# A change to a kernel

A Trainium2 kernel in raw Bass. Each change is traced through the code before it is run; then its result is given, and at the end why.

## The inputs

From the reference program:

~~~python
kernel_name = 'mk_audio_tower_d2_tok_audfeat2048_r4_163c24'
~~~

The reference program's inputs, by name, type and shape:

~~~text
x: float32 [64, 375, 64]
L0_tok_W: float32 [1024, 512]
L0_tok_b: float32 [512]
L0_tok_g1: float32 [1024]
L0_tok_b1: float32 [1024]
L0_tok_g2: float32 [512]
L0_tok_b2: float32 [512]
L0_attn_Wq: float32 [512, 2048]
L0_attn_Wk: float32 [512, 1024]
L0_attn_Wv: float32 [512, 1024]
L0_attn_Wg: float32 [512, 8]
L0_attn_Wc: float32 [2048, 512]
L0_attn_bc: float32 [512]
L0_ffn_gate_w: float32 [16, 512]
L0_ffn_expert_bias: float32 [16]
L0_ffn_w_gate: float32 [16, 256, 512]
L0_ffn_w_up: float32 [16, 256, 512]
L0_ffn_w_down: float32 [16, 512, 256]
L0_ffn_sw_gate: float32 [256, 512]
L0_ffn_sw_up: float32 [256, 512]
L0_ffn_sw_down: float32 [512, 256]
L1_attn_Wq: float32 [512, 512]
L1_attn_Wk: float32 [512, 128]
L1_attn_Wv: float32 [512, 128]
L1_attn_Wo: float32 [512, 512]
L1_ffn_w_gate: float32 [2048, 512]
L1_ffn_w_up: float32 [2048, 512]
L1_ffn_w_down: float32 [512, 2048]
~~~

## The kernel

This version passes the check below. Parts that the changes do not touch are left out, as marked.

~~~python
from contextlib import ExitStack
import numpy as np
import concourse.bass as bass
from concourse import mybir
P = 128
SEQS, SL = 64, 23
T = SEQS * SL
NT = (T + P - 1) // P
TP = NT * P
AT = 4 * SL
CW = 4 * AT
CH = T // CW
DIN, D = 1024, 512
KI, KD = DIN // P, D // P
HEADS, REP, DH = 8, 2, 128
EXP = 16
FI = 256
TOPK = 4
G4, J4, HD = 4, 4, 32
# ... lines 20 to 31 left out
AX = mybir.AxisListType
# ... lines 33 to 37 left out
class Order:
    def __init__(self, eng, sem):
        self.eng, self.sem, self.at, self.n = eng, sem, 0, 0
# ... lines 41 to 44 left out
    def enter(self, i, per):
        self.base, self.per = self.at + self.n, per
        self.at, self.n = self.base + i * per, 0
# ... lines 48 to 50 left out
def pipeline(eng, n, steps, order=None, ordered=0, turns=2, after=None):
# ... lines 52 to 57 left out
    for t in range(first):
        turn(t)
        if after and t in after:
            after[t]()
    with eng.Fori(0, (n - first) // turns) as i:
        if order:
            order.enter(i, turns * ordered)
# ... lines 65 to 70 left out
    for t in range(n, n + lags):
        turn(t)
        if after and t in after:
            after[t]()
def build(nc, t, out):
    ctx = ExitStack()
    with ctx:
        def sb(name, shape, dt=F32):
            return ctx.enter_context(nc.sbuf_tensor(name, shape, dt))
        def sem(name):
            return ctx.enter_context(nc.semaphore(name))
# ... lines 82 to 88 left out
        ident = sb("ident", [P, P])
# ... lines 90 to 94 left out
        cosT = sb("cosT", [P, CW])
        sinT = sb("sinT", [P, CW])
        bcol = sb("bcol", [P, KD])
        ebias = sb("ebias", [P, EXP])
        gst = sb("gst", [P, KD, HEADS + EXP])
# ... lines 100 to 118 left out
        Sc = [big[:].rearrange("p a b -> p (a b)")[:, x * 16 * AT:(x + 1) * 16 * AT]
# ... lines 120 to 129 left out
        def phase(specs):
            with ExitStack() as c:
                return {n: c.enter_context(nc.sbuf_tensor(n, s, d)) for n, s, d in specs}
        A = phase([("xt", [P, 2, DIN], F32), ("xh", [P, 2, DIN], F32), ("g1", [P, KI], F32), ("g1s", [P, KI], F32),
                   ("b1", [P, KI], F32), ("b1b", [P, KI, P], F32), ("bst", [P, 6, 2, 6], F32), ("mv", [P, 6, 2], F32),
                   ("nb", [P, 6], F32), ("tb", [P, D], F32), ("g2", [P, D], F32), ("b2", [P, D], F32),
                   ("wt_hi", [P, KI, D], F16), ("wt_lo", [P, KI, D], F16), ("z", [P, 2, D], F32),
                   ("xT_hi", [P, 2, KI, P], F16), ("xT_lo", [P, 2, KI, P], F16)])
        B = phase([("lg", [P, HEADS, 16], F32), ("LG", [P, HEADS, 16], F32), ("lt", [P, 3, 128], F32),
                   ("lgh", [P, 16], F32), ("LGh", [P, 16], F32),
                   ("qk", [P, 3, CW], F32), ("v1", [P, 4, DH + 1], F32), ("Dg", [P, 4, AT], F32),
                   ("gt", [P, 4, AT], F32), ("E", [P, 4, AT], F32), ("sq", [P, 2, 2, REP, AT], F32),
                   ("a", [P, 2, 2, REP, AT], F32), ("rn", [P, 2, 2, REP], F32),
                   ("yn", [P, 2, 2, REP, DH], F32), ("yT_hi", [P, REP, CW], F16),
                   ("yT_lo", [P, REP, CW], F16),
                   ("rt", [P, 8, NT, EXP], F32), ("m8", [P, NT, 8], F32),
                   ("need", [P, NT], F32)])
        with ExitStack() as c:
            DG = {n: c.enter_context(nc.sbuf_tensor(n, s, d)) for n, s, d in [
                ("qw", [P, 3, 8192], BF16)]}
            Dm = phase([("sg", [P, 2, CW], F32), ("ht", [P, 2, CW], F32)])
            Fm = phase([("qraw", [P, 5, CW], F32), ("qs", [P, 5, CW], F32), ("qr", [P, 5, CW], F32),
                        ("V1", [P, 4, G4 * HD], F32), ("mx", [P, 4, 16], F32), ("rd", [P, 16], F32)])
            Gm = phase([("jk", [P, D], F32), ("ssq", [P, NT], F32), ("am", [P, NT], F32), ("sm", [P, 3, NT], F32),
                        ("qT", [P, KD, TP], BF16), ("dq", [P, NT], F32),
# ... lines 155 to 161 stand in the diff
        wa_in, wb_in = sem("wa_in"), sem("wb_in")
        wa_hi, wb_hi = sem("wa_hi"), sem("wb_hi")
        wa_lo, wb_lo = sem("wa_lo"), sem("wb_lo")
        wt_in, wt_hi, wt_lo = [sem("wt_in0"), sem("wt_in1")], sem("wt_hi"), sem("wt_lo")
        passed = sem("passed")
        rx_ask, rz_ask, rh_ask, rc_ask, re_ask, rf_ask, rq_ask, rg_ask = [sem(f"r{x}_ask") for x in "xzhcefqg"]
        rx_done, rz_done, rh_done, rc_done, re_done, rf_done, rq_done, rg_done = [sem(f"r{x}_done") for x in "xzhcefqg"]
        dve_o, act_o, pool_o = sem("dve_o"), sem("act_o"), sem("pool_o")
        gw_hi, gw_lo = sem("gw_hi"), sem("gw_lo")
        a_norm, a_tr, a_hi, a_lo = sem("a_norm"), sem("a_tr"), sem("a_hi"), sem("a_lo")
        a_sx, a_sz, a_zn, a_row, a_b1, a_tb, a_g1 = [sem(f"a_{x}") for x in ("sx", "sz", "zn", "row", "b1", "tb", "g1")]
        a_mm, a_h = sem("a_mm"), sem("a_h")
        ln_st, ln_nr, ln_tr, ln_bs = sem("ln_st"), sem("ln_nr"), sem("ln_tr"), sem("ln_bs")
        ln_hi, ln_lo = sem("ln_hi"), sem("ln_lo")
        g_mm, g_e1, g_ln, g_lg, g_cum = [sem(f"gate_{x}") for x in ("mm", "exp", "ln", "log", "cum")]
        b_pj, b_ev = sem("b_pj"), sem("b_ev")
        b_D, b_g, b_E = sem("b_D"), sem("b_g"), sem("b_E")
        b_sc, b_sq, b_a = sem("b_sc"), sem("b_sq"), sem("b_a")
        b_av, b_yn, b_yt, b_hi, b_lo = [sem(f"b_{x}") for x in ("av", "yn", "yt", "hi", "lo")]
        b_wc, b_acc = sem("b_wc"), sem("b_acc")
        big_set, acc_set = sem("big_set"), sem("acc_set")
# ... lines 183 to 187 left out
        pool_z = sem("pool_z")
        t_in, t_done = [sem("t_in0"), sem("t_in1")], sem("t_done")
        f_pj, f_ev, f_sh, f_cos, f_rope = [sem(f"f_{x}") for x in ("pj", "ev", "sh", "cos", "rope")]
        f_sc, f_mx, f_sb, f_ex, f_s, f_pt, f_pe = [sem(f"f_{x}") for x in ("sc", "mx", "sb", "ex", "s", "pt", "pe")]
        f_md = sem("f_md")
        f_av, f_hi, f_lo = [sem(f"f_{x}") for x in ("av", "hi", "lo")]
        w_mm, w_h, w_sq, w_q, w_tr, w_ev = [sem(f"w_{x}") for x in ("mm", "h", "sq", "q", "tr", "ev")]
        w_n, w_am, w_r, x_am = sem("w_n"), sem("w_am"), sem("w_r"), sem("x_am")
        x_gu, x_dq, x_sg, x_t, x_sq, x_q = [sem(f"x_{x}") for x in ("gu", "dq", "sg", "t", "sq", "q")]
        x_tr, x_ev, x_dn, x_og = [sem(f"x_{x}") for x in ("tr", "ev", "dn", "og")]
        out_st = [sem("out_st0"), sem("out_st1")]
        block = ctx.enter_context(nc.Block())
        @block.sync
        def _(sp):
            def unit_a(n):
                sp.dma_start(st_a[:], t["wa"][n]).then_inc(wa_in, 16)
            def unit_b(n):
                sp.dma_start(st_b[:], t["wb"][n]).then_inc(wb_in, 16)
            for p in range(2):
# ... lines 207 to 218 stand in the diff
            sp.dma_start(maskT[0:AT, :], t["maskT"]).then_inc(consts_in, 16)
            sp.dma_start(ebias[:], t["ebias"].rearrange("(a n) -> a n", a=1).broadcast_to([P, EXP])).then_inc(consts_in, 16)
            unit_b(0)
            with sp.Fori(0, NT // 2 - 1) as i:
                for p in range(2):
                    sp.wait_ge(a_norm, 2 * i + p + 1)
                    sp.dma_start(A["xt"][:, p, :], t["x"][2 * i + p + 2]).then_inc(x_in[p], 16)
            sp.wait_ge(wt_lo, 2)
            sp.wait_ge(a_tb, 2)
            unit_a(0)
            with sp.Fori(0, HEADS) as i:
                sp.wait_ge(q_abs, 3 * i + 1)
                for m in range(3):
                    sp.dma_start(wq_st[:, m, :], t["ffq"][m, i]).then_inc(q_in, 16)
                sp.wait_ge(wa_lo, i + 1)
                unit_a(i + 1)
                sp.wait_ge(wb_lo, i + 1)
                unit_b(i + 1)
            with sp.Fori(HEADS, UNITS - 1) as i:
                sp.wait_ge(wa_lo, i + 1)
                unit_a(i + 1)
                sp.wait_ge(wb_lo, i + 1)
                unit_b(i + 1)
            sp.wait_ge(wa_lo, UNITS)
            sp.dma_start(st_a[:], t["wo"]).then_inc(wa_in, 16)
            with sp.Fori(0, NT // 2 - 1) as i:
                for p in range(2):
                    k = 2 * i + p
                    sp.wait_ge(x_og, k + 2)
                    sp.dma_start(out[ds(k * P, P), :], og[:, p, :]).then_inc(out_st[p], 16)
            for k in (NT - 2, NT - 1):
                rows = T - k * P if k == NT - 1 else P
                sp.wait_ge(x_og, k + 2)
                sp.dma_start(out[k * P:k * P + rows, :], og[0:rows, k % 2, :]).then_inc(out_st[k % 2], 16)
            for p in range(2):
                sp.wait_ge(out_st[p], 16 * (NT // 2) + 16)
        @block.gpsimd
        def _(pool):
# ... lines 257 to 260 left out
            def root(ask, n, src, dst, done):
                pool.wait_ge(ask, n + 1)
                nc.gpsimd.tensor_tensor(dst, src, neg_half[:, 0:src.shape[1]], ALU.pow).then_inc(done, 1)
# ... lines 264 to 266 left out
            def affine(k, p, half):
                pool.wait_ge(rows_in, 48)
                pool.wait_ge(a_zn, k + 1)
                nc.gpsimd.tensor_tensor(A["z"][:, p, :], A["z"][:, p, :], A["g2"][:], ALU.mult).then_inc(pool_z, 1)
                pool.wait_ge(pool_z, k + 1)
                pool.sem_inc(passed, 1)
                nc.gpsimd.tensor_tensor(h[:, ds(k, 1), :].rearrange("p a b -> p (a b)"), A["z"][:, p, :], A["b2"][:],
                                        ALU.add).then_inc(a_row, 1)
# ... lines 275 to 278 left out
            pool.wait_ge(r_done, 1)
            porder = Order(pool, pool_o)
            for m in range(3):
                with pool.Fori(0, 4) as i:
                    porder.enter(i, 6)
                    for p in range(2):
                        pool.dma_start(wq_st[:, p, :], t["ffq"][m, 2 * i + p]).then_inc(t_in[p], 16)
                    for p in range(2):
                        pool.wait_ge(t_in[p], 16 * (4 * m + i + 1))
                        pool.sem_inc(passed, 1)
                        porder(nc.gpsimd.tensor_scalar(wq_st[:, 2, :], wq_st[:, p, :], wsc[:, m:m + 1], 0.5,
                                                       ALU.mult, ALU.is_gt))
                        pool.sem_inc(passed, 1)
                        porder(nc.gpsimd.tensor_scalar(wq_st[:, p, :], wq_st[:, p, :], wsc[:, m:m + 1], -0.5,
                                                       ALU.mult, ALU.is_lt))
                        pool.sem_inc(passed, 1)
                        porder(nc.gpsimd.tensor_tensor(qw[:, m, ds((2 * i + p) * 1024, 1024)], wq_st[:, 2, :],
                                                       wq_st[:, p, :], ALU.subtract))
                    porder.leave(4)
            pool.sem_inc(t_done, 1)
# ... lines 299 to 305 stand in the diff
                                        ALU.subtract).then_inc(f_sb, 1)
            for j in range(5):
                cosine(0, j)
            lower(0, 0)
# ... lines 310 to 322 stand in the diff
            pipeline(pool, NT, [(0, lambda k, p, half: root(rf_ask, k, rt_in[:, p:p + 1], rt_out[:, p:p + 1], rf_done))])
            root(rq_ask, 0, rq_in[:], rq_out[:], rq_done)
            pipeline(pool, NT, [(0, lambda k, p, half: root(rg_ask, k, rq_in[:, p:p + 1], rq_out[:, p:p + 1], rg_done))])
        @block.scalar
        def _(act):
            act.sem_inc(ln_nr, 2)
            act.sem_inc(b_ev, 2)
            act.sem_inc(q_abs, 1)
            act.sem_inc(f_ev, 1)
            act.sem_inc(f_pe, 2)
            act.sem_inc(w_ev, 1)
            act.sem_inc(w_sq, 1)
            act.sem_inc(x_sq, 1)
            act.sem_inc(x_ev, 2)
            act.wait_ge(ones_set, 1)
            def split_hi(dst, src, scale, into, sem_out):
                nc.scalar.activation(dst, src, ACT.Copy, scale=scale).then_inc(sem_out, 1)
            def unit_a_hi(n, used=None, count=0):
                act.wait_ge(wa_in, 16 * (n + 1))
                if used is not None:
                    act.wait_ge(used, count)
                nc.scalar.activation(wa[0][:].rearrange("p a b -> p (a b)"), st_a[:], ACT.Copy, scale=WS).then_inc(wa_hi, 1)
            def unit_b_hi(n, used=None, count=0):
                act.wait_ge(wb_in, 16 * (n + 1))
                if used is not None:
                    act.wait_ge(used, count)
                nc.scalar.activation(wb[0][:].rearrange("p a b -> p (a b)"), st_b[:], ACT.Copy, scale=WS).then_inc(wb_hi, 1)
            def ln_rows(use):
                pipeline(act, NT, [(0, lambda k, p, half: ln_high(use * NT + k, k, 2 + p))], turns=4)
            def ln_high(n, k, bank):
                act.wait_ge(ln_tr, ready(n))
                nc.scalar.activation(nT[0][:, :, ds(k * P, P)],
                                     ps[:, bank, :].rearrange("p (a b) -> p a b", a=KD), ACT.Copy).then_inc(ln_hi, 1)
            def tok_weights():
                for j in range(2):
                    act.wait_ge(wt_in[j], 16)
                    act.wait_ge(a_g1, 1)
                    for b in range(4):
# ... lines 361 to 367 stand in the diff
                for j in range(2):
                    act.wait_ge(a_tr, 2 * k + j + 1)
                    nc.scalar.activation(A["xT_hi"][:, p, 4 * j:4 * j + 4, :],
                                         ps[:, j, :].rearrange("p (a b) -> p a b", a=4), ACT.Copy).then_inc(a_hi, 1)
            def x_norm(k, p, half):
                act.wait_ge(a_sx, k + 1)
                nc.scalar.activation(A["xh"][:, p, :], A["xt"][:, p, :], ACT.Identity, bias=A["nb"][:, p:p + 1],
                                     scale=rt_out[:, p:p + 1]).then_inc(a_norm, 1)
            def z_norm(k, p, half):
                act.wait_ge(a_sz, k + 1)
                nc.scalar.activation(A["z"][:, p, :], A["z"][:, p, :], ACT.Identity, bias=A["nb"][:, 2 + p:3 + p],
                                     scale=rt_out[:, 2 + p:3 + p]).then_inc(a_zn, 1)
            def h_norm(k, p, half):
                act.wait_ge(ln_st, k + 1)
                act.wait_ge(ln_tr, free(k))
                nc.scalar.activation(nrm[:, p, :], h[:, ds(k, 1), :].rearrange("p a b -> p (a b)"), ACT.Identity,
                                     bias=A["nb"][:, 4 + p:5 + p], scale=rt_out[:, 4 + p:5 + p]).then_inc(ln_nr, 1)
            pipeline(act, NT, [(1, tok_high), (6, lambda k, p, half: ln_high(k, k, 4 + p)), (0, x_norm), (3, z_norm),
                               (4, h_norm)], after={0: tok_weights})
            unit_a_hi(0)
            act.wait_ge(big_set, 1)
            for blk in range(KD):
                ins = nc.scalar.activation(big[:, blk, :], big[:, blk, :], ACT.Identity, bias=bcol[:, blk:blk + 1])
# ... lines 391 to 457 left out
            def moved(c, j, first=False):
                act.wait_ge(f_pj, 6 * c + j + 1)
                if j == 5:
                    if not first:
                        act.wait_ge(f_av, 4 * c + 1)
                    nc.scalar.activation(Fm["V1"][0:AT], ps[0:AT, 7, :].rearrange("p (a d) -> p a d", a=4), ACT.Copy,
                                         scale=AS / WS).then_inc(f_ev, 1)
                else:
                    if not first:
                        act.wait_ge(f_rope, c)
                    nc.scalar.activation(Fm["qraw"][:, j, :], ps[:, 7, 0:CW], ACT.Copy, scale=1.0 / WS).then_inc(f_ev, 1)
            def exponential(n, a):
                act.wait_ge(f_sb, n + 1)
                nc.scalar.activation(Sc[a][0:AT], Sc[a][0:AT], ACT.Exp, scale=float(HD) ** -0.5).then_inc(f_ex, 1)
# ... lines 472 to 475 left out
            def rotary(i, last):
                for a in range(4):
                    n = 4 * i + a
                    more = () if last else (i + 1,)
                    for c in more if a == 0 else ():
                        moved(c, 0)
                    if a != 2 and (not last or a < 3):
# ... lines 483 to 485 left out
                    for g in range(G4):
# ... lines 487 to 541 left out
        def _(pe):
# ... lines 543 to 550 left out
            def ln_turn(n, p, bank, split=None):
                pe.wait_ge(ln_nr, ready(n))
                pe.wait_ge(ln_lo, free(n) if split is None else split)
                for b in range(KD):
                    ins = nc.tensor.transpose(ps[:, bank, b * P:(b + 1) * P], nrm[:, p, b * P:(b + 1) * P], ident[:])
                ins.then_inc(ln_tr, 1)
            def split3(dst, lhs, rhs, start, stop):
                nc.tensor.matmul(dst, lhs[0], rhs[0], start=start, stop=False)
                nc.tensor.matmul(dst, lhs[0], rhs[1], start=False, stop=False)
                return nc.tensor.matmul(dst, lhs[1], rhs[0], start=False, stop=stop)
            def tok_turn(k, p, half):
                pe.wait_ge(a_norm, k + 1)
                for j in range(2):
                    pe.wait_ge(a_lo, 2 * k + j + 1)
                    for b in range(4):
                        ins = nc.tensor.transpose(ps[:, j, b * P:(b + 1) * P],
                                                  A["xh"][:, p, (4 * j + b) * P:(4 * j + b + 1) * P], ident[:])
                    ins.then_inc(a_tr, 1)
            def tok_mm(k, p, half):
                pe.wait_ge(wt_lo, 2)
                pe.wait_ge(a_lo, 2 * k + 4)
                pe.wait_ge(a_h, free(k))
                for b in range(KI):
                    ins = split3(ps[:, 2 + p, :], [A["xT_hi"][:, p, b, :], A["xT_lo"][:, p, b, :]],
                                 [A["wt_hi"][:, b, :], A["wt_lo"][:, b, :]], b == 0, b == KI - 1)
                ins.then_inc(a_mm, 1)
            def tok_shift():
                pe.wait_ge(a_b1, 1)
                for j in range(2):
                    pe.wait_ge(wt_in[j], 16)
                    for b in range(4):
# ... lines 582 to 588 stand in the diff
                for a in range(a0, a1):
                    for b in range(KD):
                        x = [nT[0][:, b, a * AT:(a + 1) * AT], nT[1][:, b, a * AT:(a + 1) * AT]]
                        ins = split3(ps[0:AT, 0, a * HEADS:(a + 1) * HEADS], x,
# ... lines 593 to 599 stand in the diff
            nc.tensor.matmul(ps[0:AT, 7, 0:16 * HEADS], tri[0:AT, :], B["lg"][0:AT].rearrange("p a b -> p (a b)"),
                             start=True, stop=True).then_inc(g_cum, 1)
            def out_proj(g, c):
                pe.wait_ge(b_lo, 2 * g + 4)
                for blk in range(4):
                    pe.wait_ge(b_acc, free(4 * g + blk))
                    for r in range(REP):
                        ins = split3(ps[:, 6 + blk % 2, 0:CW],
                                     [wb[x][:, r, blk * P:(blk + 1) * P] for x in range(2)],
                                     [B["yT_hi"][:, r, :], B["yT_lo"][:, r, :]], r == 0, r == REP - 1)
                    ins.then_inc(b_wc, 1)
            def head_project(g, c, j):
                pe.wait_ge(b_ev, free(5 * g + j))
                cols = slice(c * CW, (c + 1) * CW)
                for b in range(KD):
                    ins = split3(ps[:, (5 * c + j) % 2, 0:CW], [wa[x][:, b, j * P:(j + 1) * P] for x in range(2)],
                                 [nT[x][:, b, cols] for x in range(2)], b == 0, b == KD - 1)
                ins.then_inc(b_pj, 1)
            def head(i, last):
                for c in range(CH):
# ... lines 620 to 662 left out
                    elif not last:
                        pe.wait_ge(wa_lo, i + 2)
                        head_project(g + 1, 0, 0)
                    for j in range(2):
                        pe.wait_ge(b_yn, 2 * g + j + 1)
                        for r in range(REP):
                            for a in range(2):
                                ins = nc.tensor.transpose(ps[:, 2 + j, (2 * r + a) * AT:(2 * r + a + 1) * AT],
                                                          B["yn"][0:AT, j, a, r, :], ident[0:AT, 0:AT])
                        ins.then_inc(b_yt, 1)
                if not last:
# ... lines 674 to 689 left out
            def c_turn(k, p, half):
                pe.wait_ge(c_h, free(k))
                for b in range(KD):
                    ins = nc.tensor.transpose(ps[:, 2 + p, b * P:(b + 1) * P], big[:, b, k * P:(k + 1) * P], ident[:])
# ... lines 694 to 701 left out
            with pe.Fori(0, EXP + 1) as e:
# ... lines 703 to 714 left out
                for k in range(NT):
                    last = min((k * P + P - 1) // CW, CH - 1)
                    pe.wait_ge(m_lo, 8 * e + 2 * last + 2)
# ... lines 718 to 738 left out
            def scores(c, n, a):
# ... lines 740 to 742 left out
                for j in range(J4):
                    for g in range(G4):
                        r = slice(HD * g, HD * (g + 1))
                        ins = nc.tensor.matmul(ps[0:AT, 2 + g, j * AT:(j + 1) * AT], Fm["qr"][r, j, tok],
                                               Fm["qr"][r, 4, tok], start=True, stop=True)
                ins.then_inc(f_sc, 1)
            def turn(n, a):
                pe.wait_ge(f_s, n + 1)
                for g in range(G4):
                    pe.wait_ge(f_pe, free(4 * n + g))
                    for j in range(J4):
                        ins = nc.tensor.transpose(ps[0:AT, g % 2, j * AT:(j + 1) * AT], Sc[a][0:AT, 4 * g + j, :],
                                                  ident[0:AT, 0:AT])
                    ins.then_inc(f_pt, 1)
            def weighted(c, n, a):
                pe.wait_ge(f_lo, n + 1)
                pe.wait_ge(f_ev, 6 * c + 7)
                for g in range(G4):
                    pe.wait_ge(f_pe, ready(4 * n + g))
                    ins = nc.tensor.matmul(ps[HD * g:HD * (g + 1), 6, 0:CW], Fm["V1"][0:AT, a, HD * g:HD * (g + 1)],
# ... lines 763 to 768 left out
            def rotary(i, last):
                for a in range(4):
                    n = 4 * i + a
                    ahead = lambda: scores(i + (a + 2) // 4, n + 2, (a + 2) % 4)
                    if not last and a == 0:
                        project(i + 1, 0)
                    if a < 2 or a == 3 and not last:
                        ahead()
                    if not last and a < 2:
                        project(i + 1, (1, 4)[a])
                    turn(n, a)
                    if not last and a != 1:
                        [lambda: project(i + 1, 2), None, ahead, lambda: project(i + 1, 5)][a]()
                    weighted(i, n, a)
                    if a == 0 and not last:
# ... lines 784 to 832 left out
        def _(dve):
# ... lines 834 to 850 left out
            def split_lo(dst, src, hi, sem_out):
                V.scalar_tensor_tensor(dst, src, WS, hi, ALU.mult, ALU.subtract).then_inc(sem_out, 1)
# ... lines 853 to 858 left out
            def ask(src, scale, eps, dst, sem_out):
                V.tensor_scalar(dst, src, scale, eps, ALU.mult, ALU.add).then_inc(sem_out, 1)
# ... lines 861 to 872 left out
            def normed(dst, k, sem_out):
                V.tensor_scalar(dst, row(k), mv12[:, ds(k, 1), 0], rt_out[:, ds(k, 1)], ALU.subtract,
                                ALU.mult).then_inc(sem_out, 1)
# ... lines 876 to 883 left out
            V.tensor_scalar(A["g1s"][:], A["g1"][:], WS, None, ALU.mult).then_inc(a_g1, 1)
            dve.wait_ge(b1_in, 16)
            for b in range(KI):
                ins = V.tensor_scalar(A["b1b"][:, b, :], ones[:], A["b1"][:, b:b + 1], None, ALU.mult)
            ins.then_inc(a_b1, 1)
            def tok_weights():
                for j in range(2):
                    dve.wait_ge(wt_hi, j + 1)
                    for b in range(4):
                        ins = V.scalar_tensor_tensor(A["wt_lo"][:, 4 * j + b, :], wt_st[j][:, b * D:(b + 1) * D],
                                                     A["g1s"][:, 4 * j + b:4 * j + b + 1], A["wt_hi"][:, 4 * j + b, :],
                                                     ALU.mult, ALU.subtract)
                    ins.then_inc(wt_lo, 1)
            def tok_bias():
                dve.wait_ge(gw_hi, 1)
                split_lo(gw[1][:], gst[:], gw[0][:], gw_lo)
                dve.wait_ge(a_tb, 2)
                dve.wait_ge(rows_in, 48)
                order(V.tensor_tensor(A["tb"][:], A["tb"][:], ps[:, 7, :], ALU.add))
# ... lines 903 to 911 left out
            def shift(kind, done, sem_out):
                def step(k, p, half):
                    s = 2 * kind + p
                    dve.wait_ge(done, k + 1)
                    V.scalar_tensor_tensor(A["nb"][:, s:s + 1], A["mv"][:, s, 0:1], -1.0, rt_out[:, s:s + 1], ALU.mult,
                                           ALU.mult).then_inc(sem_out, 1)
                return step
            def x_stats(k, p, half):
                dve.wait_ge(x_in[p], 16 * (half + 1))
                moments(A["xt"][:, p, :], 0, p, 2, rx_ask, 1e-6)
            def x_low(k, p, half):
                for j in range(2):
                    dve.wait_ge(a_hi, 2 * k + j + 1)
                    V.tensor_tensor(A["xT_lo"][:, p, 4 * j:4 * j + 4, :], ps[:, j, :].rearrange("p (a b) -> p a b", a=4),
                                    A["xT_hi"][:, p, 4 * j:4 * j + 4, :], ALU.subtract).then_inc(a_lo, 1)
            def z_stats(k, p, half):
                dve.wait_ge(a_mm, ready(k))
                z = A["z"][:, p, :]
                order(V.scalar_tensor_tensor(z, ps[:, 2 + p, :], 1.0 / WS, A["tb"][:], ALU.mult, ALU.add))
                dve.sem_inc(a_h, 1)
                moments(z, 1, p, 1, rz_ask, 1e-6)
            def h_stats(k, p, half):
                dve.wait_ge(a_row, k + 1)
                moments(row(k), 2, p, 1, rh_ask, 1e-5)
            pipeline(dve, NT, [(3, z_stats), (0, x_stats), (3, shift(1, rz_done, a_sz)), (0, shift(0, rx_done, a_sx)),
# ... lines 937 to 943 stand in the diff
            order(V.tensor_scalar(lt[0:AT, 0, :], ps[0:AT, 0, 0:128], 1.0 / WS, 6.906768, ALU.mult, ALU.add))
            V.scalar_tensor_tensor(lt[0:AT, 1, :], lt[0:AT, 0, :], -1.0, lt[0:AT, 0, :], ALU.mult, ALU.max).then_inc(g_mm, 1)
            dve.wait_ge(g_ln, 1)
            V.scalar_tensor_tensor(B["lg"][0:AT], lt[0:AT, 0, :].rearrange("p (a h) -> p h a", h=HEADS), 0.0,
                                   lt[0:AT, 1, :].rearrange("p (a h) -> p h a", h=HEADS), ALU.min,
                                   ALU.subtract).then_inc(g_lg, 1)
            dve.wait_ge(g_cum, 1)
            order(V.tensor_copy(B["LG"][0:AT].rearrange("p a b -> p (a b)"), ps[0:AT, 7, 0:128]))
            order(V.memset(B["v1"][:, :, DH:DH + 1], 1.0))
            order(V.memset(asum[:], 0.0))
            dve.wait_ge(acc_set, 1)
            def accumulate(g, c):
                for blk in range(4):
                    dve.wait_ge(b_wc, 4 * g + blk + 2)
                    acc = big[:, blk, c * CW:(c + 1) * CW]
                    V.scalar_tensor_tensor(acc, ps[:, 6 + blk % 2, 0:CW], 1.0 / (WS * AS), acc, ALU.mult,
                                           ALU.add).then_inc(b_acc, 1)
            with dve.Fori(0, HEADS) as i:
                order.enter(i, 2 + CH * 5 + 1)
                order(V.tensor_copy(B["lgh"][0:AT], B["lg"][0:AT, ds(i, 1), :].rearrange("p a b -> p (a b)")))
                order(V.tensor_copy(B["LGh"][0:AT], B["LG"][0:AT, ds(i, 1), :].rearrange("p a b -> p (a b)")))
                for c in range(CH):
                    g = CH * i + c
                    V.tensor_tensor(B["Dg"][0:AT], B["lgh"][0:AT, 4 * c:4 * c + 4].unsqueeze(2).broadcast_to([AT, 4, AT]),
                                    tri[0:AT].unsqueeze(1).broadcast_to([AT, 4, AT]), ALU.mult).then_inc(b_D, 1)
                    dve.wait_ge(b_ev, ready(5 * g + 3))
                    order(V.tensor_tensor(B["gt"][0:AT], B["gt"][0:AT],
                                          B["LGh"][0:AT, 4 * c:4 * c + 4].unsqueeze(2).broadcast_to([AT, 4, AT]), ALU.subtract))
                    V.tensor_tensor(B["gt"][0:AT], B["gt"][0:AT], mask[0:AT].unsqueeze(1).broadcast_to([AT, 4, AT]),
                                    ALU.add).then_inc(b_g, 1)
                    dve.wait_ge(b_E, g + 1)
                    for j in range(2):
                        dve.wait_ge(b_sq, 2 * g + j + 1)
                        V.tensor_tensor(B["a"][0:AT, j], B["sq"][0:AT, j],
                                        B["E"][0:AT, 2 * j:2 * j + 2].unsqueeze(2).broadcast_to([AT, 2, REP, AT]),
                                        ALU.mult).then_inc(b_a, 1)
# ... lines 980 to 985 left out
                    for j in range(2):
                        dve.wait_ge(b_av, 2 * g + j + 1)
                        y = ps[0:AT, 4 + 2 * j:6 + 2 * j, 0:REP * (DH + 1)].rearrange("p a (r d) -> p a r d", r=REP)
                        order(V.tensor_scalar(B["rn"][0:AT, j], y[:, :, :, DH], 1e-6, None, ALU.add))
                        order(V.reciprocal(B["rn"][0:AT, j], B["rn"][0:AT, j]))
                        V.tensor_tensor(B["yn"][0:AT, j], y[:, :, :, 0:DH],
                                        B["rn"][0:AT, j].unsqueeze(3).broadcast_to([AT, 2, REP, DH]), ALU.mult).then_inc(b_yn, 1)
# ... lines 993 to 998 left out
                order(V.tensor_tensor(asum[:], asum[:], apart[:], ALU.add))
# ... lines 1000 to 1004 left out
            order(V.tensor_scalar(wdq[:], ps[:, 0, 0:3], 1.0 / (D * FF), 1e-5, ALU.mult, ALU.max))
            V.reciprocal(wsc[:], wdq[:]).then_inc(q_scl, 1)
            def c_add(k, p, half):
                dve.wait_ge(c_tr, ready(k))
                V.tensor_tensor(row(k), ps[:, 2 + p, :], row(k), ALU.add).then_inc(c_h, 1)
# ... lines 1010 to 1020 left out
            order(V.tensor_scalar(sc, E1, 1.0, None, ALU.add))
            order(V.reciprocal(sc, sc))
            order(V.tensor_tensor(sbz, sc, ebias[:].unsqueeze(1).broadcast_to([P, NT, EXP]), ALU.add))
# ... lines 1024 to 1026 left out
            thr = B["m8"][:, :, TOPK - 1:TOPK].broadcast_to([P, NT, EXP])
            V.tensor_tensor(gt_, sbz, thr, ALU.is_gt)
            order(V.tensor_tensor(eq, sbz, thr, ALU.is_equal))
            V.tensor_reduce(B["need"][:], gt_, AX.X, ALU.add)
            src, dst = eq, ca
            for s in (1, 2, 4, 8):
                V.tensor_copy(dst[:, :, 0:s], src[:, :, 0:s])
                order(V.tensor_tensor(dst[:, :, s:], src[:, :, s:], src[:, :, 0:EXP - s], ALU.add))
                src, dst = dst, (cb if dst is ca else ca)
            order(V.tensor_tensor(src, src, B["need"][:].unsqueeze(2).broadcast_to([P, NT, EXP]), ALU.add))
            order(V.scalar_tensor_tensor(src, src, TOPK + 0.5, eq, ALU.is_lt, ALU.mult))
            order(V.tensor_tensor(sel, src, gt_, ALU.add))
            order(V.tensor_tensor(sel, sel, sc, ALU.mult))
            order(V.tensor_reduce(B["need"][:], sel, AX.X, ALU.add))
            order(V.reciprocal(B["need"][:], B["need"][:]))
            V.memset(cw[:, EXP, :], 1.0)
            order(V.tensor_tensor(cw[:, 0:EXP, :].rearrange("p e k -> p k e"), sel,
                                  B["need"][:].unsqueeze(2).broadcast_to([P, NT, EXP]), ALU.mult))
# ... lines 1045 to 1047 left out
            def expert(e, last):
                dve.wait_ge(m_acc, 4 + NT * e)
                order(V.tensor_scalar(cwe[:], cw[:, ds(e, 1), :].rearrange("p a b -> p (a b)"), 1.0 / (WS * AS), None, ALU.mult))
                for r0 in range(8):
                    r, c, ib = 8 * e + r0, r0 // 2, r0 % 2
                    dve.wait_ge(m_sg, r + 1)
                    V.scalar_tensor_tensor(Dm["ht"][:, r0 % 2, :], ps[:, 2 * (r0 % 2) + 1, 0:CW], AS / WS,
                                           Dm["sg"][:, r0 % 2, :], ALU.mult, ALU.mult).then_inc(m_t, 1)
# ... lines 1056 to 1058 left out
                for k in range(NT):
# ... lines 1060 to 1062 left out
                    V.scalar_tensor_tensor(h[:, k, :], ps[:, 4 + k % 4, :], cwe[:, k:k + 1], h[:, k, :], ALU.mult,
                                           ALU.add).then_inc(m_acc, 1)
                    if last and k:
                        total_stats(e, k - 1)
                if last:
                    total_stats(e, NT - 1)
                unit_b_lo(HEADS + e + 1)
            def total_stats(e, k):
                dve.wait_ge(m_acc, 4 + NT * e + k + 1)
                dve.sem_inc(passed, 1)
                tile_stats(k, k % 2, k // 2)
            with dve.Fori(0, EXP) as e:
                order.enter(e, 1)
                expert(e, False)
                order.leave(EXP)
            expert(EXP, True)
            deviations(2, re_ask, re_done)
            pipeline(dve, NT, [(0, lambda k, p, half: ln_norm(2, k, p % 2)),
                               (2, lambda k, p, half: ln_low(2 * NT + k, k, 2 + p))], turns=4)
            dve.wait_ge(wa_hi, UNITS + 1)
            split_lo(wo[1][:].rearrange("p a b -> p (a b)"), st_a[:], wo[0][:].rearrange("p a b -> p (a b)"), wa_lo)
            def rotate(c, j):
                dve.wait_ge(f_ev, 6 * c + j + 2)
# ... lines 1086 to 1093 stand in the diff
                    dve.wait_ge(f_sc, 4 * c)
                V.tensor_tensor(Fm["qr"][:], Fm["qraw"][:], Fm["qs"][:], ALU.add).then_inc(f_rope, 1)
            def masked(n, a):
                dve.wait_ge(f_sc, n + 1)
                V.tensor_tensor(Sc[a][0:AT].rearrange("p (g j) s -> p g j s", j=J4),
                                ps[0:AT, 2:6, 0:CW].rearrange("p g (j s) -> p g j s", j=J4),
                                maskT[0:AT].unsqueeze(1).unsqueeze(1).broadcast_to([AT, G4, J4, AT]), ALU.add).then_inc(f_md, 1)
                dve.wait_ge(f_md, n + 2)
                V.tensor_reduce(Fm["mx"][0:AT, a], Sc[a][0:AT], AX.X, ALU.max).then_inc(f_mx, 1)
            def weights(n, a):
                dve.wait_ge(f_ex, n + 1)
                order(V.tensor_reduce(Fm["rd"][0:AT], Sc[a][0:AT], AX.X, ALU.add))
                order(V.reciprocal(Fm["rd"][0:AT], Fm["rd"][0:AT]))
                V.tensor_tensor(Sc[a][0:AT], Sc[a][0:AT], Fm["rd"][0:AT].unsqueeze(2).broadcast_to([AT, 16, AT]),
                                ALU.mult).then_inc(f_s, 1)
            for j in range(5):
                rotate(0, j)
            rotated(0, True)
            masked(0, 0)
            masked(1, 1)
            weights(0, 0)
            def rotary(i, last):
                for a in range(4):
                    n = 4 * i + a
                    if a == 0 and not last:
# ... lines 1119 to 1131 stand in the diff
                    V.tensor_tensor(nT[1][:, :, cols], ps[:, 6, 0:CW].rearrange("p (b t) -> p b t", b=KD),
                                    nT[0][:, :, cols], ALU.subtract).then_inc(f_lo, 1)
# ... lines 1134 to 1140 stand in the diff
            def w_add(k, p, half):
                dve.wait_ge(w_mm, k + 1)
                V.scalar_tensor_tensor(row(k), ps[:, p, :], 1.0 / (WS * AS), row(k), ALU.mult, ALU.add).then_inc(w_h, 1)
            def w_moments(k, p, half):
                dve.wait_ge(w_h, k + 3)
                dve.sem_inc(passed, 1)
                order(V.bn_stats(bst12[:, p, :], row(k)))
                dve.sem_inc(passed, 1)
                order(V.bn_aggr(mv12[:, p, :], bst12[:, p, :]))
                ask(mv12[:, p, 1:2], 1.0, 1e-5, rt_in[:, p:p + 1], rf_ask)
            def f_norm(k, p, half):
                dve.wait_ge(rf_done, k + 1)
                V.tensor_scalar(xn[:, ds(k, 1), :].rearrange("p a b -> p (a b)"), row(k), mv12[:, p, 0:1],
                                rt_out[:, p:p + 1], ALU.subtract, ALU.mult).then_inc(w_n, 1)
            def largest(k, p, half):
                dve.wait_ge(w_n, k + 1)
                V.tensor_reduce(Gm["am"][:, ds(k, 1)], xn[:, ds(k, 1), :].rearrange("p a b -> p (a b)"), AX.X, ALU.max,
                                apply_absolute_value=True).then_inc(w_am, 1)
            pipeline(dve, NT, [(0, w_add), (2, f_norm), (1, w_moments), (3, largest)], order, 2)
            dve.wait_ge(w_am, NT)
            def scales(am, root, sm):
                order(V.tensor_tensor(sm[0], am, root, ALU.mult))
                order(V.tensor_scalar(sm[0], sm[0], 1e-5, None, ALU.max))
                order(V.reciprocal(sm[1], sm[0]))
                order(V.scalar_tensor_tensor(sm[2], sm[1], 127.0, root, ALU.mult, ALU.mult))
# ... lines 1166 to 1170 left out
            order(V.tensor_scalar(Gm["dq"][:], sm[0], 1.0 / 127.0, None, ALU.mult))
            def quantize(k, p, half):
                src = xn[:, ds(k, 1), :].rearrange("p a b -> p (a b)")
                V.tensor_scalar(src, src, Gm["sm"][:, 2, ds(k, 1)], MAGIC, ALU.mult, ALU.add).then_inc(w_r, 1)
# ... lines 1175 to 1179 left out
            def dequantizers(k, p, half):
                order(V.tensor_copy(Gm["dqc"][:], Gm["dq"][:, ds(k, 1)]))
                V.tensor_scalar(Gm["dqe"][:, p, :], wdq[:, 0:2], Gm["dqc"][:, 0:1], None, ALU.mult).then_inc(x_dq, 1)
                dve.wait_ge(x_dq, k + 1)
            def product(f):
                def step(k, p, half):
                    dve.wait_ge(x_sg, 4 * k + f + 1)
                    V.scalar_tensor_tensor(ff[:, p, f * 512:(f + 1) * 512], ps[:, 2 * (f % 2) + 1, :],
                                           Gm["dqe"][:, p, 1:2], sgl[:, f % 2, :], ALU.mult, ALU.mult).then_inc(x_t, 1)
                return step
            def chunk_max(f):
                def step(k, p, half):
                    dve.wait_ge(x_t, ready(4 * k + f))
                    V.tensor_reduce(Gm["amf"][:, p, f:f + 1], ff[:, p, f * 512:(f + 1) * 512], AX.X, ALU.max,
                                    apply_absolute_value=True).then_inc(x_am, 1)
                return step
            def ask_root(k, p, half):
                dve.wait_ge(x_am, 4 * k + 4)
                order(V.tensor_reduce(Gm["amg"][:, p:p + 1], Gm["amf"][:, p, :], AX.X, ALU.max))
                dve.wait_ge(x_sq, 4 * k + 5)
                order(V.tensor_reduce(Gm["ssg"][:, p:p + 1], Gm["ssf"][:, p, :], AX.X, ALU.add))
                ask(Gm["ssg"][:, p:p + 1], 1.0 / FF, 1e-6, rq_in[:, p:p + 1], rg_ask)
            def rescale(k, p, half):
# ... lines 1203 to 1205 left out
                order(V.tensor_scalar(Gm["dqd"][:, p:p + 1], g[0], wdq[:, 2:3], 1.0 / 127.0, ALU.mult, ALU.mult))
                order(V.tensor_scalar(ff[:, p, :], ff[:, p, :], g[2], MAGIC, ALU.mult, ALU.add))
# ... lines 1208 to 1210 left out
            def finish(k, p, half):
                dve.wait_ge(x_dn, ready(k))
                dve.wait_ge(out_st[p], 16 * (half + 1))
                V.scalar_tensor_tensor(og[:, p, :], ps[:, 6, :], Gm["dqd"][:, p:p + 1], row(k), ALU.mult,
                                       ALU.add).then_inc(x_og, 1)
# ... lines 1216 to 1220 left out
def constants():
# ... lines 1222 to 1227 left out
    inv = np.power(np.float32(10000.0), np.float32(-2.0) * np.arange(HD // 2, dtype=np.float32) / np.float32(HD))
    ang = np.arange(SL, dtype=np.float32)[:, None] * inv[None, :].astype(np.float32)
    cos = np.tile(np.cos(ang), (1, 2)).astype(np.float32)
    sin = np.tile(np.sin(ang), (1, 2)).astype(np.float32)
    sin[:, :HD // 2] *= -1.0
    lane = np.arange(P) % HD
    p = np.arange(CW) % SL
    return dict(ident=np.eye(P, dtype=np.float32), tri=tri, mask=mask, maskT=np.ascontiguousarray(mask.T),
                cos=np.ascontiguousarray(cos[p][:, lane].T), sin=np.ascontiguousarray(sin[p][:, lane].T))
def kernel(**inp):
# ... lines 1238 to 1259 left out
    wq1 = f["L1_attn_Wq"].reshape(D, G4, J4, HD).transpose(0, 2, 1, 3).reshape(D, D)
    wa[UNITS - 1] = kmaj(wq1)
    wb[UNITS - 1] = np.concatenate([kmaj(f["L1_attn_Wk"]), kmaj(f["L1_attn_Wv"])], axis=2).reshape(P, 1024)
    arrays = {
        "x": x.reshape(NT, P, DIN), "wt": wt.transpose(1, 0, 2).reshape(2, 4, P, D).transpose(0, 2, 1, 3).reshape(2, P, 2048),
        "g1": f["L0_tok_g1"].reshape(KI, P).T, "b1": f["L0_tok_b1"].reshape(KI, P).T, "tb": f["L0_tok_b"], "g2": f["L0_tok_g2"], "b2": f["L0_tok_b2"],
        "bcol": f["L0_attn_bc"].reshape(KD, P).T, "ebias": f["L0_ffn_expert_bias"],
        "gst": np.concatenate([kmaj(f["L0_attn_Wg"]), kmaj(f["L0_ffn_gate_w"].T)], axis=2),
        "wa": wa.reshape(UNITS, P, 2048), "wb": wb,
        "wo": kmaj(f["L1_attn_Wo"].reshape(G4, J4, HD, D).transpose(1, 0, 2, 3).reshape(D, D)).reshape(P, 2048),
# ... lines 1270 to 1284 left out
~~~

## The check

Each version is built for the chip and then run in the instruction-level simulator with its race detector on. The run must end, and the outputs must be finite and agree with the reference within bounds. A version can fail by a data race, a semaphore race, a deadlock, NaN or inf, wrong values, a read of memory that it has not written, or a refusal by the build. The simulator fills memory that was never written with NaN and refuses most reads of bytes that still belong to an earlier tile.

## Change 1, to the kernel above

~~~diff
--- before.py
+++ after.py
@@ -155,7 +155,7 @@
                         ("dqe", [P, 2, 2], F32), ("dqc", [P, 1], F32), ("dqd", [P, 2], F32), ("ssf", [P, 2, NF], F32),
                         ("amf", [P, 2, NF], F32), ("amg", [P, 2], F32), ("ssg", [P, 2], F32), ("smg", [P, 3, 2], F32)])
             qw = DG["qw"]
-        consts_in = sem("consts_in")
+        consts_in, ident_in = sem("consts_in"), sem("ident_in")
         rows_in, g1_in, b1_in = sem("rows_in"), sem("g1_in"), sem("b1_in")
         ones_set = sem("ones_set")
         x_in = [sem("x_in0"), sem("x_in1")]
@@ -207,12 +207,13 @@
                 sp.sem_inc(out_st[p], 16)
             sp.dma_start(A["g1"][:], t["g1"]).then_inc(g1_in, 16)
             sp.dma_start(A["b1"][:], t["b1"]).then_inc(b1_in, 16)
+            sp.dma_start(ident[:], t["ident"]).then_inc(ident_in, 16)
             for j in range(2):
                 sp.dma_start(A["xt"][:, j, :], t["x"][j]).then_inc(x_in[j], 16)
                 sp.dma_start(wt_st[j], t["wt"][j]).then_inc(wt_in[j], 16)
             for x in ("tb", "g2", "b2"):
                 sp.dma_start(A[x][:], t[x].rearrange("(a n) -> a n", a=1).broadcast_to([P, D])).then_inc(rows_in, 16)
-            for dst, src in ((ident, "ident"), (cosT, "cos"), (sinT, "sin"), (gst, "gst"), (bcol, "bcol")):
+            for dst, src in ((cosT, "cos"), (sinT, "sin"), (gst, "gst"), (bcol, "bcol")):
                 sp.dma_start(dst[:], t[src]).then_inc(consts_in, 16)
             sp.dma_start(tri[0:AT, :], t["tri"]).then_inc(consts_in, 16)
             sp.dma_start(mask[0:AT, :], t["mask"]).then_inc(consts_in, 16)
@@ -299,7 +300,8 @@
             root(re_ask, 0, rt_in[:], rt_out[:], re_done)
             def cosine(c, j):
                 pool.wait_ge(f_sh, 5 * c + j + 1)
-                nc.gpsimd.tensor_tensor(Fm["qraw"][:, j, :], Fm["qraw"][:, j, :], cosT[:], ALU.mult).then_inc(f_cos, 1)
+                nc.gpsimd.tensor_tensor(Fm["qraw"][:, j, :], Fm["qraw"][:, j, :], cosT[:], ALU.mult)
+                nc.gpsimd.tensor_tensor(Fm["qs"][:, j, :], Fm["qs"][:, j, :], sinT[:], ALU.mult).then_inc(f_cos, 1)
             def lower(n, a):
                 pool.wait_ge(f_mx, n + 1)
                 nc.gpsimd.tensor_tensor(Sc[a][0:AT], Sc[a][0:AT], Fm["mx"][0:AT, a].unsqueeze(2).broadcast_to([AT, 16, AT]),
@@ -310,13 +312,12 @@
             lower(1, 1)
             def rotary(i, last):
                 for a in range(4):
-                    if not last and a < 2:
-                        cosine(i + 1, (0, 4)[a])
+                    for j in () if last else ((0, 1), (4,), (), ())[a]:
+                        cosine(i + 1, j)
                     if not last or a < 2:
                         lower(4 * i + a + 2, (a + 2) % 4)
-                    if not last and a == 0:
-                        for j in range(1, 4):
-                            cosine(i + 1, j)
+                    for j in () if last else ((2, 3), (), (), ())[a]:
+                        cosine(i + 1, j)
             with pool.Fori(0, CH - 1) as i:
                 rotary(i, False)
             rotary(CH - 1, True)
@@ -361,7 +362,7 @@
                         ins = nc.scalar.activation(A["wt_hi"][:, 4 * j + b, :], wt_st[j][:, b * D:(b + 1) * D],
                                                    ACT.Identity, scale=A["g1s"][:, 4 * j + b:4 * j + b + 1])
                     ins.then_inc(wt_hi, 1)
-                act.wait_ge(consts_in, 144)
+                act.wait_ge(consts_in, 128)
                 nc.scalar.activation(gw[0][:], gst[:], ACT.Copy, scale=WS).then_inc(gw_hi, 1)
             def tok_high(k, p, half):
                 act.wait_ge(a_mm, free(k))
@@ -582,7 +583,7 @@
                         ins = nc.tensor.matmul(ps[:, 7, :], A["b1b"][:, 4 * j + b, :], wt_st[j][:, b * D:(b + 1) * D],
                                                start=j == 0 and b == 0, stop=j == 1 and b == 3)
                     ins.then_inc(a_tb, 1)
-            pe.wait_ge(consts_in, 144)
+            pe.wait_ge(ident_in, 16)
             def gate_logits(a0, a1):
                 pe.wait_ge(ln_lo, ready((a1 * AT - 1) // P))
                 pe.wait_ge(gw_lo, 1)
@@ -593,7 +594,7 @@
                                      [gw[0][:, b, 0:HEADS], gw[1][:, b, 0:HEADS]], b == 0, b == KD - 1)
                 return ins
             pipeline(pe, NT, [(1, tok_turn), (6, lambda k, p, half: ln_turn(k, p, 4 + p)), (2, tok_mm)],
-                     after={1: tok_shift, NT + 2: lambda: gate_logits(0, 5), NT + 3: lambda: gate_logits(5, 10),
+                     after={0: tok_shift, NT + 2: lambda: gate_logits(0, 5), NT + 3: lambda: gate_logits(5, 10),
                             NT + 4: lambda: gate_logits(10, 13)})
             gate_logits(13, T // AT).then_inc(g_mm, 1)
             pe.wait_ge(g_lg, 1)
@@ -937,7 +938,8 @@
                                (1, x_low), (6, lambda k, p, half: ln_low(k, k, 4 + p)), (4, h_stats),
                                (4, shift(2, rh_done, ln_st))], order, 7, after={0: tok_weights, 1: tok_bias})
             unit_a_lo(0)
-            dve.wait_ge(consts_in, 144)
+            dve.wait_ge(consts_in, 128)
+            dve.wait_ge(ident_in, 16)
             order(V.tensor_copy(identb[:], ident[:]))
             dve.wait_ge(g_mm, 1)
             lt = B["lt"]
@@ -1086,8 +1088,6 @@
                 dve.sem_inc(passed, 1)
                 V.stream_shuffle(Fm["qs"][:, j, :], Fm["qraw"][:, j, :],
                                  [(x + HD // 2) % HD for x in range(HD)]).then_inc(f_sh, 1)
-                dve.wait_ge(f_sh, 5 * c + j + 1)
-                order(V.tensor_tensor(Fm["qs"][:, j, :], Fm["qs"][:, j, :], sinT[:], ALU.mult))
             def rotated(c, first=False):
                 dve.wait_ge(f_cos, 5 * c + 5)
                 if not first:
@@ -1119,13 +1119,13 @@
                         rotate(i + 1, 0)
                     if not last or a < 3:
                         weights(n + 1, (a + 1) % 4)
+                    if a < 2 and not last:
+                        rotate(i + 1, (1, 4)[a])
                     if not last or a < 2:
                         masked(n + 2, (a + 2) % 4)
                     if a == 0 and not last:
-                        rotate(i + 1, 1)
                         rotate(i + 1, 2)
                     if a == 1 and not last:
-                        rotate(i + 1, 4)
                         rotated(i + 1)
                     dve.wait_ge(f_hi, n + 1)
                     cols = ds(i * CW + a * AT, AT)
@@ -1134,7 +1134,7 @@
                     if a == 0 and not last:
                         rotate(i + 1, 3)
             with dve.Fori(0, CH - 1) as i:
-                order.enter(i, 5 + 4 * 2)
+                order.enter(i, 4 * 2)
                 rotary(i, False)
                 order.leave(CH - 1)
             rotary(CH - 1, True)
~~~

### Trace

1. Hunks in order.
 - Adds semaphore `ident_in`.
 - SP: the `ident` DMA moves ahead of the x/wt loads and increments `ident_in`; `consts_in` loses one DMA.
 - Pool `cosine`: a second multiply, `qs` by `sinT`, takes over the `f_cos` increment.
 - Pool `rotary`: cosine(1) now precedes `lower`; cosines 2 and 3 follow it; cosine(4) keeps its place.
 - ACT waits `consts_in` 128.
 - PE waits `ident_in` 16 instead of `consts_in`.
 - PE `tok_shift` moves from after turn 1 to after turn 0 (bank 7, `a_tb`).
 - DVE waits `consts_in` 128 and `ident_in` 16 before `identb`.
 - DVE `rotate` loses its own `f_sh` wait and the ordered `sinT` multiply.
 - DVE `rotary`: rotate(1) and rotate(4) move ahead of `masked`.
 - `order.enter` goes from 13 to 8.

2. Counts on `consts_in`. The loop now has four entries: cos, sin, gst and bcol. With tri, mask, maskT and ebias that is eight DMAs, and 8 × 16 = 128, the full sum of every increment. A wait at 128 therefore cannot be met by a partial mix. `ident_in` has one DMA of 16 and waits of 16. Whether an omitted line still waits 144 cannot be read; the three printed waits are all adjusted.

3. PE no longer waits on `consts_in`. Does it read any constant unprotected? `ident` is covered by `pe.wait_ge(ident_in, 16)` before the pipeline. `gw` is read after `gw_lo`: DVE issues that after `gw_hi`, and ACT issues `gw_hi` after `consts_in` 128. `tri` is read in the matmul after `pe.wait_ge(g_lg, 1)`. DVE increments `g_lg` only after its own `consts_in` 128, so the tri DMA is ordered before the matmul through DVE. The later F32 transposes again use `ident`. `identb` is copied after both DVE waits.

4. `tok_shift` after turn 0. On PE the smallest lag is 1, so turn 0 has no step with k ≥ 0 and `tok_shift` becomes the first matmul work. It waits `a_b1` 1 and `wt_in[0]`, `wt_in[1]` at 16. `a_b1` comes from DVE code before its pipeline, needing the b1 DMA and `ones`. The wt DMAs sit at the head of SP with no wait before them. None needs PE, so there is no cycle. DVE reads bank 7 in `tok_bias` after `a_tb` 2. ACT turn 0 runs `x_norm(0)` and then `tok_weights`, which also needs only DMAs and DVE's `a_g1`. The accumulation in bank 7 starts at j=0, b=0 and stops at j=1, b=3, with nothing interleaved; the next turn writes banks 0 and 1.

5. New Pool operands. `qs[:, j, :]` and `sinT` are SBUF, F32, [128, CW], the same form as `qraw` times `cosT`, with no PSUM operand. `sinT` is loaded under `consts_in`, on which Pool has no printed wait. `pool.wait_ge(f_sh, 5 * c + j + 1)` closes that, since DVE passed 128 long before its first shuffle. The same wait orders the shuffle's write of `qs[j]` before Pool's read, and its read of `qraw[j]` before Pool's write.

6. The `qraw` multiply now carries no increment. Does `f_cos` on the following multiply prove the first has landed? By the Trainium skill's GPSIMD Engine Reference, an instruction completes only when all eight cores have done their share, and each core starts N+1 after finishing its share of N. Every core's share of the first is then over once the second completes. The two touch different buffers, so the page's warning about consecutive Pool instructions reading across cores is not triggered; each core also keeps its own partitions. DVE's `rotated` waits `f_cos` 5c+5, which is all five pairs: 5 for c=0, 10 for c=1.

7. Reuse of `qs` and `qraw`. For c=1, `rotate(1, 0)` overwrites `qs[0]`, last written by Pool for c=0 and read by DVE's add. DVE waited `f_cos` 5 before that add, and its queue runs in order, so both are earlier. ACT overwrites `qraw` after `f_rope` ≥ c, incremented by the add. `qr` is rewritten after `f_sc` 4c, as before.

8. `f_sh` values. DVE order inside a trip is rotate 0, 1, 2, 3 at a=0 and 4 at a=1, still ascending. For i=0 (c=1) the values are 6, 7, 8, 9, 10. Pool waits 6, 7, then after `lower` 8, 9, then 10 at a=1. DVE is the only incrementer. In `rotate`, the `f_ev` wait is 6c+j+2: with the seed of 1, moved(1,1) brings 9, and 6+1+2 = 9.

9. Deadlock in trip i=0, a=0? DVE runs rotate(1,0), weights(1), rotate(1,1), masked(2), rotate(1,2), the f_hi wait, rotate(1,3). rotate(1,1) needs ACT's moved(1,1), which needs PE project(1,1). PE issues project(1,0), scores(2), project(1,1), then turn(0). scores(2) should need banks freed by masked(1), in the prelude. Pool runs cosine 0, 1, then lower(2). lower(2) needs masked(2), behind rotate(1,1), and cosine(1,1) needs that same rotate. No back edge appears in this group.
 The loop would close only if ACT put exponential(2) before moved(1,1). ACT's lines 483 to 485 are omitted. DVE's weights(n+1) needs only exponential(1) at this point.

10. Trip i=0, a=1. DVE: weights(2), rotate(1,4), masked(3), rotated(1). weights(2) needs exponential(2), from lower(2), which Pool issued at a=0. project(1,4) follows scores(3) on PE, so rotate(1,4) can go. Pool: cosine(1,4), lower(3). rotated waits `f_sc` 4, met by scores(3), and `f_cos` 10, issued before lower(3). A middle trip repeats this with c=i+1. In the last call `last` makes both Pool tuples empty and skips the rotates; lowers stay at a=0 and 1, matching masked at a<2.

11. Pool cosine(1,3) waits for rotate(1,3), after DVE's `f_hi` n+1. That comes from weighted(0) and weights(0), neither of which needs cosines 2 or 3.

12. `order` count. Each looped trip's remaining ordered instructions are the two in `weights`, four times: 8 = `4 * 2`. The removed one was in `rotate`, called five times, 13 − 5 = 8. Calls outside the loop go through `order` one by one.

13. Removed waits: DVE's own `f_sh` wait served only the removed in-place multiply on `qs`. `rotated` now gets `qs` through `f_cos`. `masked` still waits `f_md`, and `weights` its ordered pair, so neither leaned on it.

14. Weighing. The printed lines show no fault. The riskiest new access is Pool's in-place `qs` multiply beside the unincremented `qraw` multiply; `dve.wait_ge(f_cos, 5 * c + 5)` closes it given step 6. The remaining doubt is ACT's hidden order of exponentials against moves, and any hidden `consts_in` wait. The forecast is a pass.

Verdict before the run: it passes the check (chance of passing: 84 in 100).

### Result

The version failed with a data race.

~~~text
RaceCondition: Single-core race (core 0)
WRITE(rd) without proper synchronization with prior op READ(rd) which is DVE instruction #1505, but this WRITE is only synchronized with DVE instructions through #1504.
Prior Instruction I-7519 : DVE TensorTensor wait:S[dve_o]>=312 out=[dt.float32@big_set:[[6144, 92], [1, 1472]]] in=[dt.float32@big_set:[[6144, 92], [1, 1472]], dt.float32@rd_set:[[16, 92], [1, 16], [0, 92]]] op=AluOpType.mult  update:S[f_s]++1
Current Instruction I-7539 : DVE TensorReduce wait:S[f_ex]>=R[DVE_tmp_7536] out=[dt.float32@rd_set:[[16, 92], [1, 16]]] in=[dt.float32@big_set+1472:[[6144, 92], [92, 16], [1, 92]]] op=AluOpType.add axis=AxisListType.X  update:S[dve_o]++1
~~~

## Trying a fix

The message sets two DVE instructions against each other. The prior one, #1505 (I-7519), is the multiply ending `weights(0, 0)`: it reads `rd` and increments `f_s`. The current one, I-7539, is the reduce opening `weights(1, 1)` in trip 0: it writes `rd` but waits only `f_ex`; DVE is synchronized through #1504, the reciprocal. Between them runs `rotate(1, 0)`. Its deleted `dve.wait_ge(f_sh, 5 * c + j + 1)` awaited a shuffle issued after the multiply and thereby covered it. The change's deletion exposed the overwrite. One repair is to make DVE wait for #1505. Later pairs have `masked` between them, whose `f_md` wait covers the multiply, so only the prelude lacks cover. `f_s` at 1 names that multiply exactly and keeps the `sinT` work on Pool.

~~~diff
--- before.py
+++ after.py
@@ -1113,4 +1113,5 @@
             masked(1, 1)
             weights(0, 0)
+            dve.wait_ge(f_s, 1)
             def rotary(i, last):
                 for a in range(4):
~~~

The first `weights` call gives `f_s` its first count, as `turn(0)` on PE expects, so the new wait at 1 ends once the multiply has read `rd`. DVE is the only incrementer and its next increment follows the wait, so neither a semaphore race nor a cycle arises. The remaining risk is a hidden second fault: ACT's left-out order of exponentials and moves could deadlock with `rotate` now ahead of `masked`. A pass is likelier. Chance of passing: 80 in 100.

The patched version passed the check.

The run confirms that one DVE wait on `f_s` closes the overwrite of `rd`, and that the feared deadlock does not occur; the patched version was not run on a chip. It cures the fault and keeps every line of the change. It also makes the shuffle of `rotate(1, 0)` wait for that multiply, which the fault does not require. A wait on `f_s` at `n` before the reduce in `weights` would also order the pair, after the shuffle.

## Why change 1 failed

The deciding rule comes from the message: the race detector wants a wait even between two DVE instructions, and the order of one queue does not stand in for it. Before the change, the deleted `f_sh` wait protected the buffer, though it was written for `qs`.

Chip harm is open. The Trainium skill's VectorE page measures stale read-after-write, and one intervening DVE op removes that; here the shuffle intervenes, and the pair is write-after-read.

The trace in hindsight. Step 13 went wrong: "`weights` its ordered pair, so neither leaned on it." The ordered pair covers reduce to reciprocal to multiply inside one call. It says nothing about that multiply and the next call's reduce, because the multiply carries `f_s`, on which DVE had no printed wait. The same step's claim that the deleted `f_sh` wait served only the in-place multiply on `qs` was false too: that wait also covered the earlier read of `rd`.

Listing the DVE waits between successive `weights` calls shows the gap at the step from prelude to first trip. These lines are printed, so step 14's "The printed lines show no fault" was false as well, and its doubt went to hidden lines instead. The patched version passed with those hidden lines unchanged.

Step 12 counted the removed ordered instructions without asking what their waits covered. Step 7 rested `qs` reuse on DVE's queue running in order. The detector does not accept that reason; the `f_md` waits of the prelude's `masked` calls close the reuse of `qs` after the add.

To carry over. When a wait or an ordered instruction is removed from a DVE sequence, list every earlier DVE access it also covered, and check single buffers reused by successive calls, prelude-to-first-trip included. An ordered chain inside a helper does not protect its last read from the next call's first write when DVE waits neither for that read nor for a later DVE instruction before the write.
